# A change to a kernel

A Trainium2 kernel in raw Bass. Each change is traced through the code before it is run; then its result is given, and at the end why.

## The inputs

From the reference program:

~~~python
kernel_name = 'mk_vit_tower_cls_d1_tok_img512_r4_ab0b83'
~~~

The reference program's inputs, by name, type and shape:

~~~text
x: float32 [64, 3, 224, 224]
cls_tok: float32 [1, 1, 128]
L0_tok_conv_w: float32 [768, 128]
L0_tok_conv_b: float32 [128]
L0_tok_cls_token: float32 [1, 1, 128]
L0_tok_pos_embed: float32 [1, 197, 128]
L0_tok_ln1_w: float32 [4, 128]
L0_tok_ln1_b: float32 [4, 128]
L0_tok_qkv_w: float32 [4, 128, 384]
L0_tok_qkv_b: float32 [4, 384]
L0_tok_proj_w: float32 [4, 128, 128]
L0_tok_proj_b: float32 [4, 128]
L0_tok_ln2_w: float32 [4, 128]
L0_tok_ln2_b: float32 [4, 128]
L0_tok_fc1_w: float32 [4, 128, 256]
L0_tok_fc1_b: float32 [4, 256]
L0_tok_fc2_w: float32 [4, 256, 128]
L0_tok_fc2_b: float32 [4, 128]
L0_tok_norm_w: float32 [128]
L0_tok_norm_b: float32 [128]
L0_attn_Wq: float32 [128, 128]
L0_attn_Wk: float32 [128, 128]
L0_attn_Wv: float32 [128, 128]
L0_attn_Wo: float32 [128, 128]
L0_attn_pW1: float32 [64, 1]
L0_attn_pb1: float32 [64]
L0_attn_pW2: float32 [1, 64]
L0_attn_pb2: float32 [1]
L0_ffn_Wq: float32 [128, 1024]
L0_ffn_bq: float32 [1024]
L0_ffn_keys: float32 [8, 2, 64, 64]
L0_ffn_w_down: float32 [4096, 128]
L0_ffn_w_up: float32 [4096, 128]
~~~

## The kernel

This version passes the check below. Parts that the changes do not touch are left out, as marked.

~~~python
from contextlib import ExitStack
import concourse.bass as bass
from concourse import mybir
ALU = mybir.AluOpType
ACT = mybir.ActivationFunctionType
AX = mybir.AxisListType
F32 = mybir.dt.float32
DIM = 128
HEADS = 8
HD = DIM // HEADS
HID = 256
PATCHES = 196
TOK = PATCHES + 1
C = 99
W = 2 * C
# ... lines 16 to 24 left out
NW = 1544
class Count:
    made = []
    def __init__(self, sem, per):
        self.sem, self.per = sem, per
        Count.made.append(self)
    def after(self, it, k):
        return it * self.per + (k + 1)
# ... lines 33 to 39 left out
def build_tower(nc, ctx, B, DEPTH, x_in, base_in, convw_in, layer_in, h, ident):
    NG = B // G
    sb = lambda name, shape: ctx.enter_context(nc.sbuf_tensor(name, shape, F32))
    sem = lambda name: ctx.enter_context(nc.semaphore(name))
# ... lines 44 to 86 left out
    with ExitStack() as c2:
        sb = lambda name, shape, dt=F32: c2.enter_context(nc.sbuf_tensor(name, shape, dt))
        wts = sb("wts", [128, 2, NW])
        identb = sb("identb", [128, 128], BF16)
# ... lines 91 to 97 left out
        rest = sb("rest", [128, 2, 2, W])
# ... lines 99 to 111 left out
        bank = lambda name, p=128: c2.enter_context(nc.psum_tensor(name, [p, 512], F32))
        S = c2.enter_context(nc.psum_tensor("S", [C, 2, 512], F32))
        ST = c2.enter_context(nc.psum_tensor("ST", [C, 2, 512], F32))
        AV = bank("AV")
        WK = [bank(f"WK{i}") for i in range(3)]
# ... lines 117 to 186 left out
        filled = sem("filled")
# ... lines 188 to 201 left out
        def upto(eng, semaphore, count):
            if count > 0:
                eng.wait_ge(semaphore, count)
# ... lines 205 to 222 left out
        flat = lambda t: t.rearrange("p a b -> p (a b)")
# ... lines 224 to 262 left out
        def _(pe):
# ... lines 264 to 302 left out
            def attend(n, j, half):
# ... lines 304 to 307 left out
                for kc in range(2):
                    keys = C if kc == 0 else TOK - C
                    for g in range(4):
                        hd = 4 * half + g
# ... lines 312 to 390 left out
        def _(act):
            A = nc.scalar
            def exps(n, j, p):
                upto(act, st_ready, 4 * number(n, j) + p + 1)
                if p == 0:
                    upto(act, av_half, number(n, j))
                if p == 2:
                    upto(act, av_ready, number(n, j))
                A.activation(probs[:, p].rearrange("p h k w -> p h (k w)"), ST[:, :, 0:2 * W], ACT.Exp,
                             scale=float(HD) ** -0.5).then_inc(st_taken, 1)
# ... lines 401 to 452 left out
        def _(dve):
# ... lines 454 to 472 left out
            def split(n, k):
# ... lines 474 to 478 left out
                part = lambda i: flat(parts[:, t, i, 2 * a:2 * a + 2, :])
# ... lines 480 to 495 left out
            def maximum(n, j, p):
                upto(dve, s_ready, 4 * number(n, j) + p + 1)
                V.tensor_reduce(negmax[:, j, :, 2 * p:2 * p + 2].rearrange("p q h -> p h q"),
                                S[:, :, 0:2 * W].rearrange("p h (q k) -> p h q k", q=2)[:, :, :, 0:TOK],
                                axis=AX.X, op=ALU.max, negate=True).then_inc(s_taken, 1)
# ... lines 501 to 515 left out
            V.memset(vaug[:, :, :, :, :, 0:HD + 1], 1.0).then_inc(filled, 1)
            V.memset(vaug[:, :, :, :, :, HD + 1:32], 0.0).then_inc(filled, 1)
            V.tensor_copy(identb[:], ident[:]).then_inc(filled, 1)
            dve.wait_ge(filled, 6)
# ... lines 520 to 550 left out
        def _(pool):
            P = nc.gpsimd
            def deviations(n, norm):
                upto(pool, mv_done[norm], n + 1)
                P.tensor_scalar(rstd[:, norm], mv[:, norm, :, :, 1], EPS, None, ALU.add).then_inc(veps_done[norm], 1)
                upto(pool, veps_done[norm], n + 1)
                P.tensor_tensor(rstd[:, norm], rstd[:, norm], neghalf[:], ALU.pow).then_inc(rstd_done[norm], 1)
            def add_bias(n, norm):
# ... lines 559 to 563 left out
                P.tensor_tensor(hp, hp, w(n, col, col + 128, C).rearrange("p (n d) -> p n d", n=1)
                                .to_broadcast([C, 2 * G, DIM]), ALU.add).then_inc(bias_added[norm], 1)
            def split_max(n, j):
# ... lines 567 to 569 left out
                P.tensor_copy(mparts[:, j, :, 0], m).then_inc(msplit, 1)
                pool.wait_ge(msplit, done + 1)
                P.tensor_tensor(mrest[:, 0], m, mparts[:, j, :, 0], ALU.subtract).then_inc(msplit, 1)
                pool.wait_ge(msplit, done + 2)
                P.tensor_copy(mparts[:, j, :, 1], mrest[:, 0]).then_inc(msplit, 1)
                pool.wait_ge(msplit, done + 3)
                P.tensor_tensor(mrest[:, 1], mrest[:, 0], mparts[:, j, :, 1], ALU.subtract).then_inc(msplit, 1)
                pool.wait_ge(msplit, done + 4)
                P.tensor_copy(mparts[:, j, :, 2], mrest[:, 1]).then_inc(msplit, 1)
            P.memset(neghalf[:], -0.5).then_inc(filled, 1)
            P.memset(rstd[:], 0.0).then_inc(filled, 1)
            pool.wait_ge(filled, 6)
# ... lines 582 to 591 left out
def build_norm(nc, B, normw_in, cls_in, h):
    with ExitStack() as ctx:
        sb = lambda name, shape: ctx.enter_context(nc.sbuf_tensor(name, shape, F32))
        sem = lambda name: ctx.enter_context(nc.semaphore(name))
# ... lines 596 to 601 left out
        loaded, spare, filled, cls_stored = sem("norm_loaded"), sem("n_spare"), sem("n_filled"), sem("cls_stored")
# ... lines 603 to 618 left out
        def _(dve):
            def statistics(it, img):
# ... lines 621 to 624 left out
                dve.sem_inc(spare, 1)
# ... lines 626 to 631 left out
            with dve.Fori(0, B // G) as it:
# ... lines 633 to 641 left out
                nc.vector.tensor_tensor(z[:, 1].rearrange("p j c d -> p (j c) d"), z[:, 0].rearrange("p j c d -> p (j c) d"),
                                        row(0), ALU.mult).then_inc(scaled.sem, 1)
                dve.wait_ge(scaled.sem, scaled.after(it, 1))
                nc.vector.tensor_tensor(h[:, bass.ds(it * G, G), :, :].rearrange("p j c d -> p (j c) d"),
                                        z[:, 1].rearrange("p j c d -> p (j c) d"), row(1), ALU.add).then_inc(shifted.sem, 1)
                dve.wait_ge(shifted.sem, shifted.after(it, 1))
                dve.sem_inc(spare, 1)
        @block.gpsimd
        def _(pool):
            nc.gpsimd.memset(neghalf[:], -0.5).then_inc(filled, 1)
            pool.wait_ge(filled, 1)
            with pool.Fori(0, B // G + 1) as it:
                pool.wait_ge(mv_done.sem, mv_done.after(it, 1))
                pool.sem_inc(spare, 1)
                nc.gpsimd.tensor_scalar(rstd[:], mv[:, :, :, 1], EPS, None, ALU.add).then_inc(veps_done.sem, 1)
# ... lines 657 to 662 left out
SEG = 2 * HEADS
ROWS = HEADS * W
AT = -(-ROWS // 128)
AU = -(-AT // 2)
def build_attention(nc, B, attw_in, h, ident, tokens):
# ... lines 668 to 671 left out
    with ExitStack() as ctx:
        sb = lambda name, shape: ctx.enter_context(nc.sbuf_tensor(name, shape, F32))
        sem = lambda name: ctx.enter_context(nc.semaphore(name))
# ... lines 675 to 687 left out
        left = sb("a_left", [128, 2, AT, W])
        total = sb("a_total", [128, 2, AT])
        top = sb("a_top", [128, AT, 24])
# ... lines 691 to 703 left out
        loaded, spare, filled = sem("a_loaded"), sem("a_spare"), sem("a_filled")
# ... lines 705 to 738 left out
        def upto(eng, count, n, k):
            eng.wait_ge(count.sem, count.after(n, k))
        @block.sync
        def _(sp):
            sp.dma_start(wts[:], attw_in).then_inc(loaded, 16)
            first = 2 + C
            for n in range(B):
# ... lines 746 to 749 left out
                for slot, row in ((C - 2, 1), (C - 1, 0)):
                    sp.dma_start(to[row:row + 1, :], h[slot:slot + 1, n, 1, :]).then_inc(tokens_stored, 16)
# ... lines 752 to 823 left out
        def _(act):
            def normalise(n, img):
                upto(act, shift_done, n, 1)
                act.sem_inc(spare, 1)
# ... lines 828 to 831 left out
            def front(n, par):
                upto(act, z_turned, n, 1)
                upto(act, v_ready, n, 0)
                nc.scalar.copy(zT[:], z_ps).then_inc(zT_done.sem, 1)
# ... lines 836 to 840 left out
                nc.scalar.copy(kT[:], k_ps).then_inc(k_taken.sem, 1)
# ... lines 842 to 849 left out
            def values(n, par):
                upto(act, v_ready, n, 1)
                nc.scalar.copy(v[:, par, :, 0:DIM], v_ps.rearrange("p (n d) -> p n d", d=DIM)).then_inc(v_taken.sem, 1)
            def back(n):
# ... lines 854 to 861 left out
                act.sem_inc(spare, 1)
                nc.scalar.copy(oT[:].rearrange("p k w -> p (k w)"), OT[:, 0:2 * W]).then_inc(oT_taken.sem, 1)
            act.wait_ge(loaded, 16)
            act.wait_ge(filled, 6)
# ... lines 866 to 870 left out
            with steps(act) as it:
                for k in range(UNROLL):
# ... lines 873 to 876 left out
                    act.sem_inc(spare, 1)
# ... lines 878 to 881 left out
        def _(dve):
# ... lines 883 to 887 left out
            def statistics(n):
                upto(dve, stats_done, n, 2)
                upto(dve, shift_done, n, 0)
                dve.sem_inc(spare, 1)
# ... lines 892 to 894 left out
            def find(n, src, r):
                for half in range(2):
                    if r:
                        upto(dve, cleared, n, 2 * r - 1 + half)
                    dve.sem_inc(spare, 1)
# ... lines 900 to 907 left out
            def both_halves(n, par, src, r):
                for half in range(2):
                    upto(dve, found, n, 2 * r + 1 + half)
                    dve.sem_inc(spare, 1)
                    take_out(n, par, src, r, halves[half], half)
            def pick(n, par, next_img, first=False):
# ... lines 914 to 924 left out
                dve.sem_inc(spare, 1)
                V.memset(top[:, :, TOPK:24], 0.0).then_inc(blanked.sem, 1)
                V.tensor_reduce(small[:, 0:1, :].rearrange("p o s -> p (o s)"), top[:, :, 0:TOPK], axis=AX.X, op=ALU.add
                                ).then_inc(coef_done.sem, 1)
                V.tensor_scalar(small[:, 1, :], total[:, par, :], 1e-8, 1e-8, ALU.add, ALU.mult).then_inc(coef_done.sem, 1)
                statistics(n + 2)
                upto(dve, blanked, n, 1)
                dve.sem_inc(spare, 1)
                take_out(n, par, left[:, par], 2, halves[0][:3])
                upto(dve, coef_done, n, 2)
                V.tensor_tensor(small[:, 2, :], small[:, 0, :], small[:, 1, :], ALU.add).then_inc(coef_done.sem, 1)
                take_out(n, par, left[:, par], 2, halves[0][3:], 0)
                upto(dve, coef_done, n, 3)
                V.reciprocal(small[:, 3, :], small[:, 2, :]).then_inc(coef_done.sem, 1)
                take_out(n, par, left[:, par], 2, halves[1], 1)
            V.memset(v[:], 0.0).then_inc(filled, 1)
            V.memset(mag[:, :, AT - 1, :], 0.0).then_inc(filled, 1)
            V.memset(left[:, :, AT - 1, :], 0.0).then_inc(filled, 1)
            V.memset(total[:, :, AT - 1:AT], 0.0).then_inc(filled, 1)
            V.memset(top[:, AT - 1, :], 0.0).then_inc(filled, 1)
            dve.wait_ge(filled, 6)
# ... lines 946 to 949 left out
            with steps(dve) as it:
                for k in range(UNROLL):
# ... lines 952 to 955 left out
                    V.tensor_tensor(hp, hp, PR[:, 0:2 * DIM], ALU.add).then_inc(added.sem, 1)
                    upto(dve, added, n, 1)
                    dve.sem_inc(spare, 1)
        @block.gpsimd
        def _(pool):
            def deviations(n):
                upto(pool, mv_done, n, 1)
                upto(pool, z_done, n, 0)
                pool.sem_inc(spare, 1)
                nc.gpsimd.tensor_scalar(nmean[:], mv[:, :, 0], -1.0, None, ALU.mult).then_inc(nmean_done.sem, 1)
                nc.gpsimd.tensor_scalar(rstd[:], mv[:, :, 1], EPS, None, ALU.add).then_inc(veps_done.sem, 1)
# ... lines 967 to 970 left out
                nc.gpsimd.tensor_tensor(shift[:], nmean[:], rstd[:], ALU.mult).then_inc(shift_done.sem, 1)
            def weigh(n, par):
                upto(pool, coef_done, n, 4)
                upto(pool, cleared, n, 6)
                pool.sem_inc(spare, 1)
                nc.gpsimd.tensor_tensor(wgt[:], mag[:, par], left[:, par], ALU.subtract).then_inc(kept.sem, 1)
                upto(pool, kept, n, 1)
                nc.gpsimd.tensor_tensor(wgt[:], wgt[:], small[:, 3:4, :].rearrange("p o s -> p s o").to_broadcast([128, AT, W]),
                                        ALU.mult).then_inc(scaled.sem, 1)
            nc.gpsimd.memset(neghalf[:], -0.5).then_inc(filled, 1)
            pool.wait_ge(filled, 6)
# ... lines 982 to 984 left out
            weigh(0, 0)
            with steps(pool) as it:
                for k in range(UNROLL):
# ... lines 988 to 990 left out
                    weigh(n + 1, 1 - par)
FK = 64
TK = 8
NP = 32
TP = 128
STEP = 2 * TP
TG = 32
TL = 2
TURN = 4
# ... lines 1000 to 1006 stand in the diff
    R = SEG * TK
    T = B * W
# ... lines 1009 to 1012 left out
    with ExitStack() as ctx:
        sb = lambda name, shape, dt=F32: ctx.enter_context(nc.sbuf_tensor(name, shape, dt))
        sem = lambda name: ctx.enter_context(nc.semaphore(name))
        bank = lambda name: ctx.enter_context(nc.psum_tensor(name, [128, 512], F32))
        wd = sb("f_wd", [DIM, NP, 128])
        wu = sb("f_wu", [128, NP, DIM])
        wc = sb("f_wc", [128, 2 * HEADS * FK])
        bias = sb("f_bias", [3, 2 * HEADS * FK], BF16)
        ones = sb("f_ones", [3, TP], BF16)
        iota = sb("f_iota", [128, 128, TL], BF16)
# ... lines 1023 to 1028 left out
        shift = sb("f_shift", [TP, 2])
        neghalf = sb("f_neghalf", [TP, 2])
        z = sb("f_z", [TP, 2, DIM])
# ... lines 1032 to 1057 stand in the diff
        AA = [[bank(f"f_AA{s}{c}") for c in range(2)] for s in range(2)]
        OT = bank("f_OT")
        loaded, big_loaded, spare, filled = sem("f_loaded"), sem("f_big_loaded"), sem("f_spare"), sem("f_filled")
        comp_ready, comp_taken = sem("f_comp_ready"), sem("f_comp_taken")
# ... lines 1062 to 1068 stand in the diff
        veps_done = Count(sem("f_veps_done"), 1)
        rstd_done = Count(sem("f_rstd_done"), 1)
        shift_done = Count(sem("f_shift_done"), 1)
        z_done = Count(sem("f_z_done"), 1)
        z_turned = Count(sem("f_z_turned"), 1)
        z_taken = Count(sem("f_z_taken"), 1)
        s_ready = Count(sem("f_s_ready"), 4)
        s_taken = Count(sem("f_s_taken"), 4)
        cols_done = Count(sem("f_cols_done"), 1)
        idx_ready = Count(sem("f_idx_ready"), 1)
        idx_taken = Count(sem("f_idx_taken"), 1)
        diff_done = Count(sem("f_diff_done"), 1)
        exp_done = Count(sem("f_exp_done"), 1)
        inner_ready = Count(sem("f_inner_ready"), NP // 2)
        inner_taken = Count(sem("f_inner_taken"), NP // 2)
        hot_done = Count(sem("f_hot_done"), GROUPS)
        hotc_done = Count(sem("f_hotc_done"), GROUPS)
        hotp_done = Count(sem("f_hotp_done"), GROUPS)
        aa_ready = [Count(sem(f"f_aa_ready{i}"), UNITS // 2) for i in range(2)]
        aa_taken = [Count(sem(f"f_aa_taken{i}"), UNITS // 2) for i in range(2)]
# ... lines 1089 to 1091 left out
        def upto(eng, count, it, k):
            eng.wait_ge(count.sem, count.after(it, k))
# ... lines 1094 to 1103 left out
        with ExitStack() as c2:
# ... lines 1105 to 1127 left out
            def _(pe):
# ... lines 1129 to 1134 left out
                for n in range(2):
                    for s in range(8):
                        mm = nc.tensor.matmul(AA[0][n][:, s * FK:s * FK + FK], bt[:, 8 * n + s, :], kt[:, 8 * n + s, :],
# ... lines 1138 to 1140 left out
            def _(dve):
# ... lines 1142 to 1145 left out
                    nc.vector.tensor_copy(dst[:, (n % 2) * 512:(n % 2) * 512 + 512], src[:]).then_inc(comp_taken, 1)
                dve.wait_ge(big_loaded, 48)
                nc.vector.tensor_copy(iota[:], numbers[:].rearrange("p (i o) -> p i o", o=1).to_broadcast([128, 128, TL])
# ... lines 1149 to 1156 stand in the diff
                nc.vector.tensor_tensor(brest[:, 0], bc[:], bparts[:, 0], ALU.subtract).then_inc(split, 1)
                dve.wait_ge(split, 2)
                nc.vector.tensor_copy(bparts[:, 1], brest[:, 0]).then_inc(split, 1)
                dve.wait_ge(split, 3)
                nc.vector.tensor_tensor(brest[:, 1], brest[:, 0], bparts[:, 1], ALU.subtract).then_inc(split, 1)
# ... lines 1162 to 1164 left out
        hot = sb("f_hot", [128, 2, TG // TL, 128, TL], BF16)
        act_in = sb("f_act", [128, 2, NP, STEP])
        hotp = sb("f_hotp", [128, 2, TG // TL, 3, NP, TL], BF16)
# ... lines 1168 to 1194 left out
                sp.wait_ge(stored[p], 16 * (NS // 2))
        @block.tensor
# ... lines 1197 to 1203 stand in the diff
                for c in range(2):
                    mm = nc.tensor.transpose(WK[:, c * TP:c * TP + TP], z[:, c, :], ident[:])
                mm.then_inc(z_turned.sem, 1)
            def scores(fr, par, k):
# ... lines 1208 to 1211 left out
                nc.tensor.matmul(WK[:], zT[:, par, c * TP:c * TP + TP], wc[:, 512 * f:512 * f + 512], start=True, stop=False)
                nc.tensor.matmul(WK[:], ones[:], bias[:, 512 * f:512 * f + 512], start=False, stop=True).then_inc(s_ready.sem, 1)
# ... lines 1214 to 1221 stand in the diff
                    if k >= 2:
                        upto(pe, inner_taken, fr, k - 1)
# ... lines 1224 to 1230 left out
            def weights(n, u):
                g, slot = u // 2, u % 2
                upto(pe, hot_done, n, g + 1)
                upto(pe, aa_taken[slot], n, u // 2)
                for t in range(UNIT):
                    tt = slot * UNIT + t
                    for pt in range(3):
                        for c in range(2):
                            mm = nc.tensor.matmul(AA[slot][c][:, t * NP:t * NP + NP], hot[64 * c:64 * c + 64, g % 2, tt // TL, :, tt % TL],
                                                  hotp[64 * c:64 * c + 64, g % 2, tt // TL, pt, :, tt % TL],
                                                  start=(pt == 0), stop=(pt == 2))
                mm.then_inc(aa_ready[slot].sem, 1)
            def project(n, par, c):
                if c == 0:
                    for i in range(2):
                        upto(pe, aa_taken[i], n, aa_taken[i].per)
# ... lines 1247 to 1253 left out
            for fr in range(2):
                turn_z(fr)
# ... lines 1256 to 1263 stand in the diff
                    weights(n, u)
                    if has2:
                        if u == 2:
# ... lines 1267 to 1274 stand in the diff
            project(NS - 1, (NS - 1) % 2, 1)
        @block.scalar
        def _(act):
            def normalise(fr, par):
                upto(act, shift_done, fr, 1)
                act.sem_inc(spare, 1)
# ... lines 1281 to 1284 left out
            def copy_z(fr, par):
                upto(act, z_turned, fr, 1)
                nc.scalar.copy(zT[:, par, :], WK[:, 0:STEP]).then_inc(z_taken.sem, 1)
            def copy_scores(fr, par, k):
                c, f = k // 2, k % 2
                upto(act, s_ready, fr, k + 1)
                nc.scalar.copy(sc[:, par, c, 4 * f:4 * f + 4].rearrange("p h s k -> p (h s k)"), WK[:]).then_inc(s_taken.sem, 1)
            def relu(fr, par, some):
                for k in some:
# ... lines 1294 to 1299 stand in the diff
            for fr in range(2):
                act.wait_ge(hx_loaded[fr], 16)
                normalise(fr, fr)
# ... lines 1303 to 1317 stand in the diff
                for u in range(2, UNITS):
# ... lines 1319 to 1327 stand in the diff
            segs = [(c, hd, side) for c in range(2) for hd in range(HEADS) for side in range(2)]
            n_step = [0]
            def mark(ins):
                n_step[0] = n_step[0] % dve_step.per + 1
                ins.then_inc(dve_step.sem, 1)
            def met(fr):
                upto(dve, dve_step, fr, n_step[0])
                dve.sem_inc(spare, 1)
            def then(ins, fr):
                mark(ins)
                met(fr)
            def statistics(fr, par):
# ... lines 1340 to 1344 left out
                dve.sem_inc(spare, 1)
# ... lines 1346 to 1348 left out
            def best_keys(fr, par):
                upto(dve, s_taken, fr, 4)
# ... lines 1351 to 1389 stand in the diff
                                     topf[:].rearrange("p a d c h -> p (a d c) h").rearrange("p e (o h) -> p e o h", o=1
                                                                                            ).to_broadcast([TP, 4 * TK, TK, HEADS]),
                                     ALU.mult))
# ... lines 1393 to 1438 stand in the diff
                                ALU.is_equal).then_inc(hotc_done.sem, 1)
                if g >= 2:
                    upto(dve, aa_ready[1], n, g - 1)
                elif not isinstance(n, int) or n > 0:
                    upto(dve, aa_ready[1], n - 1, g + 3)
                dve.sem_inc(spare, 1)
                upto(dve, hotc_done, n, g + 1)
                e = 3 * t0 // TL
                V.tensor_tensor(hotp[:, g % 2], hotc[:].rearrange("p o a n l -> p a o n l").to_broadcast([128, TG // TL, 3, NP, TL]),
                                part[:, par].rearrange("p a k l -> p (a k) l")[:, e:e + 3 * TG // TL].rearrange(
                                    "p (e o) l -> p e o l", o=1).to_broadcast([128, 3 * TG // TL, NP, TL]).rearrange(
                                        "p (a k) n l -> p a k n l", k=3),
                                ALU.mult).then_inc(hotp_done.sem, 1)
# ... lines 1452 to 1528 stand in the diff
        def _(pool):
            def deviations(n):
                upto(pool, mv_done, n, 1)
                upto(pool, z_done, n, 0)
                pool.sem_inc(spare, 1)
                nc.gpsimd.tensor_scalar(nmean[:], mv[:, :, 0], -1.0, None, ALU.mult).then_inc(nmean_done.sem, 1)
                nc.gpsimd.tensor_scalar(rstd[:], mv[:, :, 1], EPS, None, ALU.add).then_inc(veps_done.sem, 1)
                upto(pool, veps_done, n, 1)
                nc.gpsimd.tensor_tensor(rstd[:], rstd[:], neghalf[:], ALU.pow).then_inc(rstd_done.sem, 1)
# ... lines 1538 to 1550 stand in the diff
        ident = ctx.enter_context(nc.sbuf_tensor("ident", [128, 128], F32))
        ident_loaded = ctx.enter_context(nc.semaphore("ident_loaded"))
        with ExitStack() as c1:
            h = c1.enter_context(nc.sbuf_tensor("h", [C, B, 2, DIM], F32))
            with nc.Block() as block:
                @block.sync
                def _(sp):
                    sp.dma_start(ident[:], ident_in).then_inc(ident_loaded, 16)
                    sp.wait_ge(ident_loaded, 16)
            with ExitStack() as c2:
                build_tower(nc, c2, B, DEPTH, x_in, base_in, convw_in, layer_in, h, ident)
            build_norm(nc, B, normw_in, cls_in, h)
            build_attention(nc, B, attw_in, h, ident, tokens)
        build_ffn(nc, B, ffnq_in, ffnk_in, ffnb_in, iota_in, wdown_in, wup_in, tokens, out.rearrange("b p d -> (b p) d"), ident)
def lay_out(inputs, B):
# ... lines 1566 to 1579 left out
    L = g("qkv_w").shape[0]
    wt = np.zeros((L, 128, NW), f)
# ... lines 1582 to 1600 left out
    for hd in range(HEADS):
# ... lines 1602 to 1626 left out
~~~

## The check

Each version is built for the chip and then run in the instruction-level simulator with its race detector on. The run must end, and the outputs must be finite and agree with the reference within bounds. A version can fail by a data race, a semaphore race, a deadlock, NaN or inf, wrong values, a read of memory that it has not written, or a refusal by the build. The simulator fills memory that was never written with NaN and refuses most reads of bytes that still belong to an earlier tile.

## Change 1, to the kernel above

~~~diff
--- before.py
+++ after.py
@@ -1000,7 +1000,9 @@
 GROUPS = TP // TG
 UNIT = 16
 UNITS = TP // UNIT
-INNER = (0, 2, 5, 8, 10, 13, 16)
+INNER = (0, 2, 4, 6, 8, 10, 16)
+RANK0 = 1032
+EVEN0 = 258
 def build_ffn(nc, B, ffnq_in, ffnk_in, ffnb_in, iota_in, wdown_in, wup_in, tokens, out, ident):
     BF16 = mybir.dt.bfloat16
     U32 = mybir.dt.uint32
@@ -1032,26 +1034,28 @@
         zT = sb("f_zT", [128, 2, STEP])
         sc = sb("f_sc", [TP, 2, 2, HEADS, 2, FK])
         top = sb("f_top", [TP, SEG, 2, TK])
-        topi = sb("f_topi", [TP, SEG, 2, TK], U32)
+        topi = sb("f_topi", [TP, TK, 2, 2, HEADS], U32)
         topf = sb("f_topf", [TP, TK, 2, 2, HEADS], BF16)
         pairs = sb("f_pairs", [TP, SEG, TK, TK])
         best = sb("f_best", [TP, SEG, TK])
-        besti = sb("f_besti", [TP, SEG, TK], U32)
-        rank = sb("f_rank", [TP, 2, SEG, TK], U32)
+        besti = sb("f_besti", [TP, 2, TK, HEADS], U32)
         rankf = sb("f_rankf", [TP, 2, 2, TK, HEADS], BF16)
         places8 = sb("f_places8", [TP, TK, 2 * R], BF16)
         same = sb("f_same", [TP, TK, 2 * R], BF16)
         pick = sb("f_pick", [TP, TK, 2 * R], BF16)
         half = sb("f_half", [TP, TK // 2 + TK // 4, 2 * R], BF16)
         got = sb("f_got", [TP, 2, R])
-        goti = sb("f_goti", [TP, 3, R], U32)
-        gotf = sb("f_gotf", [TP, 2, R])
-        cols = sb("f_cols", [TP, 3, R])
+        even = sb("f_even", [TP, R], BF16)
+        odd = sb("f_odd", [TP, R])
+        cols = sb("f_cols", [TP, 2, R], BF16)
+        wcol = sb("f_wcol", [TP, R])
+        wparts = sb("f_wparts", [TP, 3, R], BF16)
+        wrest = sb("f_wrest", [TP, 2, R])
+        identb = sb("f_identb", [128, 128], BF16)
         ex = sb("f_ex", [TP, 3, SEG, TK])
         esum = sb("f_esum", [TP, 2, SEG])
         idx = sb("f_idx", [128, 2, 2, TP], BF16)
         part = sb("f_part", [128, 2, TP // TL, 3, TL], BF16)
-        rest = sb("f_rest", [128, 2, TP])
         hotc = sb("f_hotc", [128, 1, TG // TL, NP, TL], BF16)
         WK = bank("f_WK")
         IN = [bank(f"f_IN{i}") for i in range(2)]
@@ -1062,7 +1066,14 @@
         hx_loaded = [sem(f"f_hx_loaded{p}") for p in range(2)]
         hr_loaded = [sem(f"f_hr_loaded{p}") for p in range(2)]
         stored = [sem(f"f_stored{p}") for p in range(2)]
-        dve_step = Count(sem("f_dve_step"), 19)
+        dve_step = Count(sem("f_dve_step"), 12)
+        best_found = Count(sem("f_best_found"), 1)
+        paired = Count(sem("f_paired"), 1)
+        pairs_found = Count(sem("f_pairs_found"), 1)
+        numbered = Count(sem("f_numbered"), 1)
+        topf_done = Count(sem("f_topf_done"), 1)
+        weights_done = Count(sem("f_weights_done"), 1)
+        split_step = Count(sem("f_split_step"), 5)
         stats_done = Count(sem("f_stats_done"), 2)
         mv_done = Count(sem("f_mv_done"), 1)
         nmean_done = Count(sem("f_nmean_done"), 1)
@@ -1149,8 +1160,10 @@
                                       ).then_inc(filled, 1)
                 nc.vector.memset(ones[:], 1.0).then_inc(filled, 1)
                 for a in range(TK):
-                    last = nc.vector.memset(places8[:, a, :], float(a))
+                    nc.vector.memset(places8[:, a, 0:R], float(RANK0 + TK * a))
+                    last = nc.vector.memset(places8[:, a, R:2 * R], float(a))
                 last.then_inc(filled, 1)
+                nc.vector.tensor_copy(identb[:], ident[:]).then_inc(filled, 1)
                 dve.wait_ge(comp_taken, 4)
                 nc.vector.tensor_copy(bparts[:, 0], bc[:]).then_inc(split, 1)
                 dve.wait_ge(split, 1)
@@ -1197,7 +1210,7 @@
         def _(pe):
             def turn_z(fr):
                 if not isinstance(fr, int) or fr >= 2:
-                    upto(pe, idx_taken, fr - 2, 1)
+                    upto(pe, idx_taken, fr - 2, 2)
                 elif fr == 1:
                     upto(pe, s_taken, 0, 4)
                 upto(pe, z_done, fr, 1)
@@ -1214,8 +1227,12 @@
             def turn_cols(fr, behind):
                 upto(pe, s_taken, behind, 4)
                 upto(pe, cols_done, fr, 1)
+                upto(pe, split_step, fr, 5)
+                wk = WK[:].bitcast(BF16)
+                for k in range(2):
+                    mm = nc.tensor.transpose(wk[:, k * TP:k * TP + TP], cols[:, k, :], identb[:])
                 for k in range(3):
-                    mm = nc.tensor.transpose(WK[:, k * TP:k * TP + TP], cols[:, k, :], ident[:])
+                    mm = nc.tensor.transpose(wk[:, (2 + k) * TP:(3 + k) * TP], wparts[:, k, :], identb[:])
                 mm.then_inc(idx_ready.sem, 1)
             def inner(fr, par, some):
                 for k in some:
@@ -1256,8 +1273,8 @@
                 for k in range(4):
                     scores(fr, fr, k)
             inner(0, 0, range(NP // 2))
-            turn_cols(0, 1)
             for n, pair, par, has1, has2, behind in steps(pe):
+                turn_cols(n, n + 1 if has1 else n)
                 for u in range(UNITS):
                     if behind and u < 2:
                         project(n - 1, 1 - par, u)
@@ -1267,8 +1284,6 @@
                             turn_z(n + 2)
                         elif 3 <= u < 7:
                             scores(n + 2, par, u - 3)
-                    if has1 and u == UNITS - 1:
-                        turn_cols(n + 1, n + 2 if has2 else n + 1)
                     if has1 and u >= 2:
                         inner(n + 1, 1 - par, range(INNER[u - 2], INNER[u - 1]))
             project(NS - 1, (NS - 1) % 2, 0)
@@ -1294,6 +1309,15 @@
                     upto(act, inner_ready, fr, k + 1)
                     nc.scalar.activation(act_in[:, par, 2 * k:2 * k + 2, :].rearrange("p n w -> p (n w)"), IN[k % 2][:],
                                          ACT.Relu).then_inc(inner_taken.sem, 1)
+            def copy_cols(fr, par):
+                upto(act, idx_ready, fr, 1)
+                wk = WK[:].bitcast(BF16)
+                nc.scalar.copy(idx[:, par], wk[:, 0:2 * TP].rearrange("p (n t) -> p n t", n=2)).then_inc(idx_taken.sem, 1)
+                nc.scalar.copy(part[:, par].rearrange("p a k l -> p k a l"),
+                               wk[:, 2 * TP:5 * TP].rearrange("p (k a l) -> p k a l", k=3, l=TL)).then_inc(idx_taken.sem, 1)
+            def key_numbers(fr):
+                upto(act, numbered, fr, 1)
+                nc.scalar.copy(topf[:], topi[:]).then_inc(topf_done.sem, 1)
             def exps(fr):
                 upto(act, diff_done, fr, 1)
                 nc.scalar.activation(ex[:, 1], ex[:, 0], ACT.Exp).then_inc(exp_done.sem, 1)
@@ -1303,15 +1327,15 @@
                 copy_z(fr, fr)
                 for k in range(4):
                     copy_scores(fr, fr, k)
+            key_numbers(0)
+            exps(0)
             relu(0, 0, range(NP // 2))
-            exps(0)
             for n, pair, par, has1, has2, behind in steps(act):
+                copy_cols(n, par)
                 if has2:
                     act.wait_ge(hx_loaded[par], pair * 16 + 32)
                     normalise(n + 2, par)
                     copy_z(n + 2, par)
-                    upto(act, cols_done, n, 1)
-                    act.sem_inc(spare, 1)
                 if has1 and behind:
                     upto(act, out_ready, n - 1, 1)
                     act.sem_inc(spare, 1)
@@ -1319,9 +1343,11 @@
                     if has2 and 3 <= u < 7:
                         copy_scores(n + 2, par, u - 3)
                     if has1:
+                        if u == 2:
+                            key_numbers(n + 1)
+                        if u == UNITS - 1:
+                            exps(n + 1)
                         relu(n + 1, 1 - par, range(INNER[u - 2], INNER[u - 1]))
-                        if u == 5:
-                            exps(n + 1)
         @block.vector
         def _(dve):
             V = nc.vector
@@ -1351,39 +1377,38 @@
                 dve.sem_inc(spare, 1)
                 for c, hd, side in segs:
                     last = V.max(top[:, c * HEADS + hd, side, :], sc[:, par, c, hd, side, :])
-                mark(last)
-            def key_numbers(fr, par, some):
-                for c, hd, side in some:
-                    V.max_index(topi[:, c * HEADS + hd, side, :], top[:, c * HEADS + hd, side, :], sc[:, par, c, hd, side, :])
-            def pair_up(fr):
-                mark(V.tensor_tensor(pairs[:],
-                                     top[:, :, 0, :].rearrange("p s (a o) -> p s a o", o=1).to_broadcast([TP, SEG, TK, TK]),
-                                     top[:, :, 1:2, :].to_broadcast([TP, SEG, TK, TK]), ALU.add))
+                last.then_inc(best_found.sem, 1)
+            def key_numbers(fr, par):
+                upto(dve, best_found, fr, 1)
+                for c, hd, side in segs:
+                    last = V.max_index(topi[:, :, side, c, hd], top[:, c * HEADS + hd, side, :], sc[:, par, c, hd, side, :])
+                last.then_inc(numbered.sem, 1)
             def best_pairs(fr):
-                met(fr)
-                V.tensor_copy(topf[:].rearrange("p a d c h -> p (c h) d a"), topi[:])
+                upto(dve, paired, fr, 1)
                 for s in range(SEG):
                     last = V.max(best[:, s, :], pairs[:, s].rearrange("p a b -> p (a b)"))
+                last.then_inc(pairs_found.sem, 1)
+            def pair_numbers(fr):
+                upto(dve, pairs_found, fr, 1)
+                for s in range(SEG):
+                    last = V.max_index(besti[:, s // HEADS, :, s % HEADS], best[:, s, :], pairs[:, s].rearrange("p a b -> p (a b)"))
                 mark(last)
-            def pair_numbers(fr):
+            def first_ranks(fr):
                 met(fr)
-                V.tensor_tensor(ex[:, 0], best[:], best[:, :, 0:1].to_broadcast([TP, SEG, TK]), ALU.subtract).then_inc(diff_done.sem, 1)
-                for s in range(SEG):
-                    last = V.max_index(besti[:, s, :], best[:, s, :], pairs[:, s].rearrange("p a b -> p (a b)"))
-                mark(last)
-            def ranks(fr):
+                mark(V.tensor_scalar(rankf[:, 0], besti[:], RANK0 - 3.5, None, ALU.add))
+            def second_ranks(fr):
                 met(fr)
-                V.tensor_scalar(rank[:, 0], besti[:], 3, None, ALU.logical_shift_right)
-                then(V.tensor_scalar(rank[:, 1], besti[:], 7, None, ALU.bitwise_and), fr)
-                for d in range(2):
-                    last = V.tensor_copy(rankf[:, d].rearrange("p c k h -> p c h k"), rank[:, d].rearrange("p (c h) k -> p c h k", c=2))
-                mark(last)
-            def numbers_at_ranks(fr):
+                flat = lambda x: x.rearrange("p c k h -> p (c k h)")
+                mark(V.scalar_tensor_tensor(flat(rankf[:, 1]), flat(besti[:]), float(RANK0), flat(rankf[:, 0]),
+                                            ALU.add, ALU.subtract))
+            def compare_ranks(fr):
                 met(fr)
                 mark(V.tensor_tensor(same[:],
                                      rankf[:].rearrange("p d c k h -> p (d c k h)").rearrange("p (o r) -> p o r", o=1
                                                                                              ).to_broadcast([TP, TK, 2 * R]),
                                      places8[:], ALU.is_equal))
+            def numbers_at_ranks(fr):
+                upto(dve, topf_done, fr, 1)
                 met(fr)
                 mark(V.tensor_tensor(pick[:].rearrange("p a (e k h) -> p (a e) k h", k=TK, h=HEADS),
                                      same[:].rearrange("p a (e k h) -> p (a e) k h", k=TK, h=HEADS),
@@ -1393,46 +1418,35 @@
             def add_up(fr):
                 met(fr)
                 mark(V.tensor_tensor(half[:, 0:4], pick[:, 0:4], pick[:, 4:8], ALU.add))
-                met(fr)
+                upto(dve, exp_done, fr, 1)
+                V.tensor_reduce(esum[:, 0, :], ex[:, 1], axis=AX.X, op=ALU.add).then_inc(dve_step.sem, 1)
+                n_step[0] += 1
+                upto(dve, dve_step, fr, n_step[0] - 1)
                 mark(V.tensor_tensor(half[:, 4:6], half[:, 0:2], half[:, 2:4], ALU.add))
-                met(fr)
+                upto(dve, dve_step, fr, n_step[0] - 1)
+                V.reciprocal(esum[:, 1, :], esum[:, 0, :]).then_inc(dve_step.sem, 1)
+                n_step[0] += 1
+                upto(dve, dve_step, fr, n_step[0] - 1)
                 mark(V.tensor_tensor(got[:].rearrange("p d r -> p (d r)"), half[:, 4], half[:, 5], ALU.add))
             def places(fr):
+                upto(dve, dve_step, fr, n_step[0] - 1)
+                V.tensor_tensor(wcol[:].rearrange("p (c k h) -> p c h k", c=2, k=TK),
+                                ex[:, 1].rearrange("p (c h) k -> p c h k", c=2),
+                                esum[:, 1, :].rearrange("p (c h o) -> p c h o", c=2, o=1).to_broadcast([TP, 2, HEADS, TK]),
+                                ALU.mult).then_inc(weights_done.sem, 1)
                 met(fr)
-                mark(V.tensor_copy(goti[:, 0, :], got[:, 1]))
-                upto(dve, exp_done, fr, 1)
-                esums = V.tensor_reduce(esum[:, 0, :], ex[:, 1], axis=AX.X, op=ALU.add)
-                mark(esums)
+                then(V.tensor_scalar(even[:], got[:, 1], EVEN0 - 0.5, None, ALU.add), fr)
+                mark(V.scalar_tensor_tensor(odd[:], got[:, 1], float(EVEN0), even[:], ALU.add, ALU.subtract))
+                V.tensor_scalar(cols[:, 1, :], even[:], -float(EVEN0), 0.5, ALU.add, ALU.mult)
                 met(fr)
-                V.tensor_scalar(goti[:, 1, :], goti[:, 0, :], 1, None, ALU.logical_shift_right)
-                V.tensor_scalar(goti[:, 2, :], goti[:, 0, :], 1, None, ALU.bitwise_and)
-                then(V.reciprocal(esum[:, 1, :], esum[:, 0, :]), fr)
-                V.tensor_copy(cols[:, 1, :], goti[:, 1, :])
-                V.tensor_copy(gotf[:, 0, :], goti[:, 2, :])
-                then(V.tensor_tensor(cols[:, 2, :].rearrange("p (c k h) -> p c h k", c=2, k=TK),
-                                     ex[:, 1].rearrange("p (c h) k -> p c h k", c=2),
-                                     esum[:, 1, :].rearrange("p (c h o) -> p c h o", c=2, o=1).to_broadcast([TP, 2, HEADS, TK]),
-                                     ALU.mult), fr)
-                V.scalar_tensor_tensor(cols[:, 0, :], gotf[:, 0, :], float(FK), got[:, 0],
+                V.scalar_tensor_tensor(cols[:, 0, :], odd[:], float(FK), got[:, 0],
                                        ALU.mult, ALU.add).then_inc(cols_done.sem, 1)
-            def split_cols(fr, par):
-                upto(dve, idx_ready, fr, 1)
-                wt = WK[:, 2 * TP:3 * TP].rearrange("p (a l) -> p a l", l=TL)
-                piece = lambda k: part[:, par, :, k, :]
-                left = lambda k: rest[:, k].rearrange("p (a l) -> p a l", l=TL)
-                mark(V.tensor_copy(piece(0), wt))
-                V.tensor_copy(idx[:, par], WK[:, 0:2 * TP].rearrange("p (n t) -> p n t", n=2))
-                met(fr)
-                V.tensor_tensor(left(0), wt, piece(0), ALU.subtract).then_inc(idx_taken.sem, 1)
-                upto(dve, idx_taken, fr, 1)
-                dve.sem_inc(spare, 1)
-                then(V.tensor_copy(piece(1), left(0)), fr)
-                then(V.tensor_tensor(left(1), left(0), piece(1), ALU.subtract), fr)
-                then(V.tensor_copy(piece(2), left(1)), fr)
             def spread(x, k):
                 return x.rearrange("p (a o l) -> p a o l", o=1, l=TL).to_broadcast([128, TG // TL, k, TL])
             def hot_group(n, par, g):
                 t0 = g * TG
+                if g == 0:
+                    upto(dve, idx_taken, n, 2)
                 upto(dve, hotp_done, n, g)
                 V.tensor_tensor(hotc[:, 0], spread(idx[:, par, 1, t0:t0 + TG], NP),
                                 iota[:, 0:NP, :].rearrange("p (o n) l -> p o n l", o=1).to_broadcast([128, TG // TL, NP, TL]),
@@ -1452,77 +1466,76 @@
                 V.tensor_tensor(hot[:, g % 2], spread(idx[:, par, 0, t0:t0 + TG], 128),
                                 iota[:].rearrange("p (o n) l -> p o n l", o=1).to_broadcast([128, TG // TL, 128, TL]),
                                 ALU.is_equal).then_inc(hot_done.sem, 1)
-            def weigh(n, par, u):
+            def weigh(n, par, u, some=(0, 1)):
                 slot, t0 = u % 2, u * UNIT
                 if u == 0:
                     upto(dve, inner_taken, n, NP // 2)
                 upto(dve, aa_ready[slot], n, u // 2 + 1)
-                for c in range(2):
+                for c in some:
                     sl = act_in[:, par, :, c * TP + t0:c * TP + t0 + UNIT]
                     last = V.tensor_tensor(sl, sl, AA[slot][c][:].rearrange("p (t n) -> p n t", n=NP), ALU.mult)
-                last.then_inc(aa_taken[slot].sem, 1)
+                if c == 1:
+                    last.then_inc(aa_taken[slot].sem, 1)
             def add_back(n, par):
                 upto(dve, out_ready, n, 1)
                 hp = hr[:, par].rearrange("p c d -> p (c d)")
                 V.tensor_tensor(hp, hp, OT[:, 0:2 * DIM], ALU.add).then_inc(added.sem, 1)
-            dve.wait_ge(filled, 4)
+            dve.wait_ge(filled, 5)
             dve.wait_ge(big_loaded, 48)
             for fr in range(2):
                 dve.wait_ge(hx_loaded[fr], 16)
                 statistics(fr, fr)
             best_keys(0, 0)
-            met(0)
-            key_numbers(0, 0, segs)
-            pair_up(0)
-            for stage in (best_pairs, pair_numbers, ranks):
-                stage(0)
+            key_numbers(0, 0)
+            best_pairs(0)
+            pair_numbers(0)
+            first_ranks(0)
+            second_ranks(0)
+            compare_ranks(0)
             numbers_at_ranks(0)
             add_up(0)
             places(0)
-            split_cols(0, 0)
-            hot_group(0, 0, 0)
             assert n_step[0] == dve_step.per, n_step
             for n, pair, par, has1, has2, behind in steps(dve):
                 fr, other = n + 1, 1 - par
                 if has2:
                     dve.wait_ge(hx_loaded[par], pair * 16 + 32)
                     statistics(n + 2, par)
-                hot_group(n, par, 1)
                 if has1:
                     best_keys(fr, other)
-                weigh(n, par, 0)
+                hot_group(n, par, 0)
                 if has1:
-                    met(fr)
-                    key_numbers(fr, other, segs[:16])
-                weigh(n, par, 1)
-                hot_group(n, par, 2)
+                    key_numbers(fr, other)
+                hot_group(n, par, 1)
                 if behind:
                     dve.wait_ge(hr_loaded[other], pair * 16 + 16 * par)
                     add_back(n - 1, other)
-                if has1:
-                    key_numbers(fr, other, segs[16:])
-                    pair_up(fr)
+                weigh(n, par, 0)
+                weigh(n, par, 1)
+                hot_group(n, par, 2)
                 weigh(n, par, 2)
+                weigh(n, par, 3)
                 if has1:
                     best_pairs(fr)
-                weigh(n, par, 3)
                 hot_group(n, par, 3)
+                weigh(n, par, 4)
+                weigh(n, par, 5)
                 if has1:
                     pair_numbers(fr)
-                weigh(n, par, 4)
+                weigh(n, par, 6, (0,))
                 if has1:
-                    ranks(fr)
-                weigh(n, par, 5)
+                    first_ranks(fr)
+                weigh(n, par, 6, (1,))
+                if has1:
+                    second_ranks(fr)
+                weigh(n, par, 7, (0,))
+                if has1:
+                    compare_ranks(fr)
+                weigh(n, par, 7, (1,))
                 if has1:
                     numbers_at_ranks(fr)
-                weigh(n, par, 6)
-                if has1:
                     add_up(fr)
                     places(fr)
-                weigh(n, par, 7)
-                if has1:
-                    split_cols(fr, other)
-                    hot_group(fr, other, 0)
             dve.wait_ge(hr_loaded[(NS - 1) % 2], 16 * (NS // 2))
             add_back(NS - 1, (NS - 1) % 2)
         @block.gpsimd
@@ -1538,13 +1551,44 @@
                 upto(pool, nmean_done, n, 1)
                 upto(pool, rstd_done, n, 1)
                 nc.gpsimd.tensor_tensor(shift[:], nmean[:], rstd[:], ALU.mult).then_inc(shift_done.sem, 1)
+            def split_weights(fr):
+                P = nc.gpsimd
+                upto(pool, weights_done, fr, 1)
+                P.tensor_copy(wparts[:, 0], wcol[:]).then_inc(split_step.sem, 1)
+                upto(pool, split_step, fr, 1)
+                P.tensor_tensor(wrest[:, 0], wcol[:], wparts[:, 0], ALU.subtract).then_inc(split_step.sem, 1)
+                upto(pool, split_step, fr, 2)
+                P.tensor_copy(wparts[:, 1], wrest[:, 0]).then_inc(split_step.sem, 1)
+                upto(pool, split_step, fr, 3)
+                P.tensor_tensor(wrest[:, 1], wrest[:, 0], wparts[:, 1], ALU.subtract).then_inc(split_step.sem, 1)
+                upto(pool, split_step, fr, 4)
+                P.tensor_copy(wparts[:, 2], wrest[:, 1]).then_inc(split_step.sem, 1)
+            def pair_up(fr, gated):
+                upto(pool, best_found, fr, 1)
+                if gated:
+                    upto(pool, hot_done, fr - 1, 1)
+                nc.gpsimd.tensor_tensor(pairs[:],
+                                        top[:, :, 0, :].rearrange("p s (a o) -> p s a o", o=1).to_broadcast([TP, SEG, TK, TK]),
+                                        top[:, :, 1:2, :].to_broadcast([TP, SEG, TK, TK]), ALU.add).then_inc(paired.sem, 1)
+            def differences(fr, gated):
+                upto(pool, pairs_found, fr, 1)
+                if gated:
+                    upto(pool, hot_done, fr - 1, GROUPS)
+                nc.gpsimd.tensor_tensor(ex[:, 0], best[:], best[:, :, 0:1].to_broadcast([TP, SEG, TK]),
+                                        ALU.subtract).then_inc(diff_done.sem, 1)
             nc.gpsimd.memset(neghalf[:], -0.5).then_inc(filled, 1)
-            pool.wait_ge(filled, 4)
+            pool.wait_ge(filled, 5)
             deviations(0)
             deviations(1)
+            pair_up(0, False)
+            differences(0, False)
             for n, pair, par, has1, has2, behind in steps(pool):
+                split_weights(n)
                 if has2:
                     deviations(n + 2)
+                if has1:
+                    pair_up(n + 1, True)
+                    differences(n + 1, True)
 def build(nc, B, DEPTH, x_in, base_in, convw_in, layer_in, ident_in, normw_in, cls_in, attw_in, ffnq_in, ffnk_in, ffnb_in, iota_in, wdown_in, wup_in, out):
     tokens = nc.dram_tensor("tokens", (B * W, DIM), F32).ap()
     with ExitStack() as ctx:
~~~

### Trace

1. The diff, hunk by hunk.
   - Constants: `INNER` regrouped, `RANK0 = 1032` and `EVEN0 = 258` added.
   - Buffers: `topi` and `besti` take new layouts. `rank`, `goti`, `gotf`, `rest` go. `even`, `odd`, `wcol`, `wparts`, `wrest`, `identb` come, and `cols` becomes bf16 with two planes.
   - Counts: `dve_step` goes from 19 to 12. New are `best_found`, `paired`, `pairs_found`, `numbered`, `topf_done`, `weights_done` (1 each) and `split_step` (5).
   - Setup: `places8` in halves, `identb` filled, `filled` 4 to 5.
   - PE: `turn_z` waits `idx_taken, fr - 2, 2`. `turn_cols` makes five bf16 transposes into `WK` and moves to the head of the step.
   - ACT: `copy_cols`, `key_numbers` added, `exps` moved.
   - DVE: stages rebuilt, `split_cols` gone, `hot_group` waits `idx_taken, n, 2` at g = 0, `weigh` split by `c`.
   - Pool: `split_weights`, `pair_up`, `differences`.

2. Do the rounding tricks give exact integers? bf16 spacing is 8 in [1024, 2048). With `besti` = 8a + r, `RANK0 - 3.5` gives 1032 + 8a + (r - 3.5), at most 3.5 from a multiple of 8, so `rankf[:, 0]` = 1032 + 8a. The second stage gives r. `places8` holds 1032 + 8a and a, matching. Spacing in [256, 512) is 2: got 2m gives 257.5 + 2m, got 2m + 1 gives 258.5 + 2m, both rounding to 258 + 2m. `odd` is the parity, `cols[:, 1]` is m up to 31, and `cols[:, 0]` is at most 127, exact in bf16. The arithmetic holds.

3. Does `dve_step` come to 12? `pair_numbers` 1, `first_ranks` 2, `second_ranks` 3, `compare_ranks` 4, `numbers_at_ranks` 5. In `add_up`: half 6, esum 7, half 8, reciprocal 9, got 10. In `places`: even 11, odd 12. The waits at `n_step[0] - 1` target 6 before the second half, 7 before the reciprocal, 8 before `got` and 9 before `wcol`, each the producer of the operand read. The Trainium skill gives VectorE as a strict FIFO queue, so a count stands for the earlier of its own increments. This closes.

4. Are the transposes legal? `WK` is 512 fp32, 1024 bf16 after the bitcast, and 5 × 128 = 640 are used. Input, identity and output are bf16, at unit step and even length; the Trainium skill's PSUM page says such pairs land at their own addresses. `identb` is written by DVE, whose `filled` wait of 5 (iota, ones, places, identb, neghalf) precedes `cols_done`, which PE awaits.

5. Are the new cross-engine buffers ordered? `pairs`: Pool writes after `best_found` and, when gated, `hot_done` of the step, which follows the previous `pair_numbers` on DVE; `best_pairs` waits `paired`. `topf`: ACT writes after `numbered`, DVE reads after `topf_done`. `topi` is rewritten only after `numbers_at_ranks` had met the earlier `topf_done`. `ex[:, 0]` of n + 1 needs `pairs_found`, after DVE met `exp_done` of n. `wparts` is read after `split_step, fr, 5`, and its next overwrite follows DVE's waits on `aa_ready` of the step, which PE signals after those transposes. These are ordered.

6. Can the moved waits cycle? ACT's `exps(n + 1)` at u = 7 needs Pool's `differences`, hence `hot_done` group 3 and `best_pairs`. Group 3 needs `aa_ready[1]` at 2, which is PE's u = 3, whose inner work is served by relu before ACT reaches u = 7. `key_numbers(n + 1)` at u = 2 needs DVE past `hot_group(n, par, 0)`, which needs only ACT's earlier `copy_cols`. No cycle is found.

7. How does `idx_taken` count? The declaration is `idx_taken = Count(sem("f_idx_taken"), 1)`, and no hunk touches it. Formerly `split_cols` raised it once per step. Now `copy_cols` ends both of its copies, into `idx` and into `part`, with `.then_inc(idx_taken.sem, 1)`: two per step. The wait value is `it * self.per + (k + 1)`, so `upto(dve, idx_taken, n, 2)` asks for n + 3. The constant 1 in `after` suits counts primed at 1: `upto(pool, mv_done, n, 1)` with per 1 asks n + 2 after n + 1 increments. The priming is in lines left out, but the passing code's waits need it.

8. By hand, with that priming:
   - n = 0: the wait is for 3; the two copies bring 1 to 3. Correct.
   - n = 1: the wait is for 4; the value is 3 on entry and the first copy, into `idx`, makes it 4. The copy into `part` makes 5. DVE passes after the `idx` copy alone.
   - n = 2: the wait is for 5, already reached by the copies of step 1. DVE passes before either copy of step 2.
   - A middle step n has 2n + 1 on entry against a wait of n + 3, more slack each time.

9. Does another wait order DVE's reads behind ACT's copies? In step 1 DVE goes through `statistics`, `best_keys` with `s_taken` of frame 2 (ACT work of step 0) and then `hot_group(1, 1, 0)`. `hotp_done, n, g` and `hotc_done` are DVE's own, and the `aa_ready[1]` wait for `n - 1, g + 3` concerns PE's weights of step 0, before `turn_cols(1)`. None follows `copy_cols(1)`. So the `hotp` multiply reads `part[:, par]` with nothing ordering it behind ACT's write of `part`. From n = 2, should that many steps run, `hotc` and `hot` read `idx` equally unordered; `copy_cols(2)` still waits for PE's transposes, so stale bytes are likely.

10. Is PE's use of the same count at fault too? `turn_z(3)` waits for `idx_taken, 1, 2`, which passes early while ACT may still read `WK`. But it also waits `z_done` of the frame, and `normalise` is queued on ACT after `copy_cols`, a strict FIFO engine. That place is covered; the DVE reads are not.

11. Weighing: step 0 is clean on the printed lines. The first fault is at step 1, where `part` is written by ACT and read by DVE with no order on any schedule, followed by `idx` in later steps. Wrong values would come of it, but the unordered accesses are met first. Both increments of `idx_taken` in each step come from one FIFO engine, so a report about the semaphore itself is less likely than one about the data. The forecast is a data race in SBUF.

Verdict before the run: it fails with a data race (chance of passing: 4 in 100).

### Result

The version failed with a data race.

~~~text
RaceCondition: Single-core race (core 0)
READ(f_part) without proper synchronization with prior op WRITE(f_part) which is Activation instruction #4721, but this READ is only synchronized with Activation instructions through #4720.
Prior Instruction I-62111 : ACT TensorCopy out=[dt.bfloat16@f_part_set+384:[[768, 128], [2, 3], [6, 64], [1, 2]]] in=[dt.bfloat16@f_WK_set+256:[[1024, 128], [1, 384]]]  update:S[f_idx_taken]++1
Current Instruction I-63167 : DVE TensorTensor wait:S[f_hotc_done]>=6 out=[dt.bfloat16@f_hotp_set:[[6144, 128], [1, 3072]]] in=[dt.bfloat16@f_hotc_set:[[1024, 128], [64, 16], [0, 3], [1, 64]], dt.bfloat16@f_part_set+384:[[768, 128], [2, 48], [0, 32], [1, 2]]] op=AluOpType.mult  update:S[f_hotp_done]++1
~~~

## Trying a fix

Steps 7 to 9 found this: `f_part_set+384` is step 1's `part`, written by Activation #4721, while the DVE multiply is synchronized only through #4720, the `idx` copy. `idx_taken` needs per 2; that mends `turn_z` as well as `hot_group`, and keeps both increments.

~~~diff
--- before.py
+++ after.py
@@ -1088,5 +1088,5 @@
         cols_done = Count(sem("f_cols_done"), 1)
         idx_ready = Count(sem("f_idx_ready"), 1)
-        idx_taken = Count(sem("f_idx_taken"), 1)
+        idx_taken = Count(sem("f_idx_taken"), 2)
         diff_done = Count(sem("f_diff_done"), 1)
         exp_done = Count(sem("f_exp_done"), 1)
~~~

With per 2 and the likely priming of 1, both waits ask for 2n + 3, exactly the value after both copies of step n. Each wait follows work that needs neither DVE's `hot_group` nor PE's later `turn_z`, so a deadlock is unlikely. The next increments wait on `idx_ready`, which follows DVE's wait. The remaining risk is a second race hidden by the first, or values outside the bounds; the other new counts agree with their increments. Chance of passing: 87 in 100.

The patched version passed the check.

The run confirms that `per` 2 passes the check; the patched version was not run on a chip. The patch cures the fault and keeps every part of the change.

In `turn_z` the patch corrects a wait that was short by the same slip, though by step 10 `z_done` already held the order there; the line that raises `z_done` is left out. The priming of 1 also stands in left-out lines and is inferred from the waits of the passing code.

## Why change 1 failed

The rule, from `after` in the code: `per` must equal the increments of one trip. Before the change `split_cols` raised the count once, and DVE itself wrote `part` and `idx` and read them.

A chip would be exposed too: the Trainium skill's architecture page says engines run in parallel and synchronise only through semaphores. At n = 1 `part`, and from n = 2 both `idx` and `part`, could be read stale (not run on a chip).

The trace in hindsight. The forecast was right, by the true cause. Steps 7 to 9 decided it. Step 6 is false where `hot_group(n, par, 0)` "needs only ACT's earlier `copy_cols`": for n > 0 it also waits on PE by `upto(dve, aa_ready[1], n - 1, g + 3)`, as step 9 itself notes. That wait concerns the previous step, so no cycle follows. The priming and the body of `statistics` rested on left-out lines; the reported pair bears both out at n = 1. The later `idx` reads of step 9 were not observed to fail, and nothing printed shows that stale bytes there are "likely" rather than possible; the patched version's 2n + 3 closes them.

To carry over. When a change alters how many times a trip raises a counter, as here where one increment became two, check that the counter's per-trip constant still equals that number, and work the wait out for the second and third trips, since the first trip comes out right.
